# A change to a kernel

A Trainium2 kernel in raw Bass. Each change is traced through the code before it is run; then its result is given, and at the end why.

## The inputs

From the reference program:

~~~python
kernel_name = 'mk_dlrm_tower_d1_rec_r8_418a2e'
~~~

The reference program's inputs, by name, type and shape:

~~~text
dense_ctx: float32 [2048, 16]
ids: int32 [2048, 32]
tbl_0: float32 [1000, 16]
tbl_1: float32 [125000, 16]
tbl_2: float32 [12500, 16]
tbl_3: float32 [1000, 16]
tbl_4: float32 [1000, 16]
tbl_5: float32 [1250, 16]
tbl_6: float32 [125000, 16]
tbl_7: float32 [125000, 16]
tbl_8: float32 [12500, 16]
tbl_9: float32 [1000, 16]
tbl_10: float32 [125000, 16]
tbl_11: float32 [12500, 16]
tbl_12: float32 [1250, 16]
tbl_13: float32 [12500, 16]
tbl_14: float32 [1250, 16]
tbl_15: float32 [125000, 16]
tbl_16: float32 [1250, 16]
tbl_17: float32 [12500, 16]
tbl_18: float32 [1000, 16]
tbl_19: float32 [1250, 16]
tbl_20: float32 [1000, 16]
tbl_21: float32 [1000, 16]
tbl_22: float32 [12500, 16]
tbl_23: float32 [125000, 16]
tbl_24: float32 [12500, 16]
tbl_25: float32 [12500, 16]
tbl_26: float32 [125000, 16]
tbl_27: float32 [1000, 16]
tbl_28: float32 [12500, 16]
tbl_29: float32 [1250, 16]
tbl_30: float32 [1000, 16]
tbl_31: float32 [1250, 16]
W_top1: float32 [208, 512]
b_top1: float32 [512]
W_top2: float32 [512, 256]
b_top2: float32 [256]
W_top3: float32 [256, 1]
L0_rec_W0: float32 [32, 32, 64]
L0_rec_W1: float32 [32, 64, 64]
L0_rec_W2: float32 [32, 64, 64]
~~~

## The kernel

This version passes the check below.

~~~python
from contextlib import ExitStack
import concourse.bass as bass
from concourse import mybir
import numpy as np
ALU = mybir.AluOpType
ACT = mybir.ActivationFunctionType
AX_X = mybir.AxisListType.X
F32 = mybir.dt.float32
I32 = mybir.dt.int32
P = 128
FIELDS = 32
DIM = 16
K = 64
BATCH = 2048
Q = P // FIELDS
SB = 64
STEPS = BATCH // SB
COLS = SB * DIM
BLK = COLS // 2
XI = COLS // Q // DIM
TILES = BATCH // P
C0 = 5
CP = C0 - 1
CL = FIELDS * K // P
NT = CL // 2
NA = CP
POOL_CHUNK = NT - 1
CD = CL - 1
RING = 10
SP_QUADS, ACT_QUADS = (0, 1), (2, 3)
ALL_QUADS = 0, 2, 1, 3
H1, H2 = 512, 256
DENSE = 16
TOP = K + DENSE
GROUPS_L1 = [(0, 3), (3, 2), (5, 2), (8, 3), (11, 3), (14, 2)]
GROUPS_L2 = [(0, 2), (2, 3), (5, 2), (8, 3), (11, 1), (12, 2), (14, 2)]
GROUPS_LAST = [(0, 2), (2, 3), (5, 2), (8, 3), (11, 1), (12, 2), (14, 1), (15, 1)]
A_USED = CD - (NT - NA)
POOL_AFTER_L1, POOL_AFTER_L2 = 9, 11
POOL_AFTER_L1_OF_0, POOL_AFTER_L2_OF_0 = 1, 14
L0_AFTER = 3
L0_OF_1_AFTER = 10, 13
L0_OF_2_AFTER = 7
DVE_L0_OF_2_BEFORE = 2
GATHERED_BEFORE, THEN = 44, 4
LAST_GROUP = TILES // 2
MLP_AFTER = 5
BUSY_BETWEEN, BUSY_BEHIND = 2, 4
BUSY_AT_END = 2, 1
LAST_PAIR_AFTER = {1: 0, 9: 1}, {4: 2, 12: 3}
def mlp_part_of_turn(s):
    group, part = divmod(s - 4, 4)
    return (group, part) if s >= 4 and (group, part) != (0, 3) else None
def mlp_before(group):
    return 3 + 4 * (group - 1) if group > 0 else 0
def mlp_until(s):
    group, part = divmod(max(0, s - 4), 4)
    return 0 if s < 4 else 3 if (group, part) == (0, 3) else mlp_before(group) + part + 1
def tiles_of(group):
    return slice(max(0, 2 * group - 1), min(2 * group + 1, TILES))
def z_cols(t):
    return slice((t + 1) % 2 * P, ((t + 1) % 2 + 1) * P)
def gathers_before(s):
    return min(GATHERED_BEFORE + XI * s, XI * STEPS)
def sums_by_act(s):
    return s >= 4
def stored(s):
    return 32 * (s + 2)
def l0_by_dve(s):
    return min(2 * CP * (s + 1), 5 * CP)
def l0_by_pool(s):
    return CP * (s - 1) - CP // 2
def of_block(x, b):
    return x.rearrange("p (h b n) -> p b h n", h=2, b=2)[:, b]
def halves(acc):
    return acc.rearrange("p (h n) -> p h n", h=2)
def dve_slot(c):
    return c if c < POOL_CHUNK else c - 1
def dve_from(s, layer):
    if layer == 1:
        return max(0, 2 * CD * s - CD)
    return min(2 * CD * (s + 1), 2 * CD * STEPS - CD)
def pool_from(s, layer):
    if layer == 1:
        return max(0, 2 * s - 1)
    return min(2 * s + 2, 2 * STEPS - 1)
def build_kernel(nc, ids, table, first_row, dense_t, w0_mh, w0_hm, w1, w2, w_top1, b_top1, w_top2,
                 b_top2, w_top3, scratch, y):
    with ExitStack() as ctx:
        def sb(name, shape, dt=F32):
            return ctx.enter_context(nc.sbuf_tensor(name, shape, dt))
        def psum(name, shape, dt=F32):
            return ctx.enter_context(nc.psum_tensor(name, shape, dt))
        def sem(name):
            return ctx.enter_context(nc.semaphore(name))
        ids_s = sb("ids_s", [P, STEPS * XI], I32)
        first_s = sb("first_s", [P, 1], I32)
        x_rows = sb("x_rows", [P, 2, XI * DIM])
        spread = sb("spread", [P, 3, NT, COLS])
        q_tile = sb("q_tile", [P, COLS])
        p_dve = sb("p_dve", [P, RING, COLS])
        p_pool = sb("p_pool", [P, COLS])
        x_s = sb("x_s", [P, 2, COLS])
        p_l0 = sb("p_l0", [P, C0, COLS])
        out_l = sb("out_l", [P, 3, BLK])
        z = sb("z", [P, 2, 3, 2, SB // 2])
        z_all = sb("z_all", [P, 2, 2 * P])
        h1 = sb("h1", [P, H1 // P, 2 * P])
        h2 = h1[:, 0:H2 // P, :]
        y_row = h1[0:1, H2 // P, :]
        w0_b = sb("w0_b", [P, CP, K])
        w0_s = sb("w0_s", [P, C0, K])
        w1_s = sb("w1_s", [P, CL, K])
        w2_s = sb("w2_s", [P, CL, K])
        wt1 = sb("wt1", [P, 2, H1])
        wt2 = sb("wt2", [P, H1 // P, H2])
        small = sb("small", [P, (H1 + 2 * H2) // P])
        bt1, bt2, wt3 = small[:, 0:H1 // P], small[:, H1 // P:(H1 + H2) // P], small[:, (H1 + H2) // P:]
        acc0 = psum("acc0", [P, BLK])
        acc1 = [psum(f"acc1_{u}", [P, BLK]) for u in range(2)]
        acc2 = psum("acc2", [P, BLK])
        xa = psum("xa", [P, COLS])
        xb = psum("xb", [P, COLS])
        ids_loaded = sem("ids_loaded")
        ids_rest_loaded = sem("ids_rest_loaded")
        w_loaded = sem("w_loaded")
        ids_ready = sem("ids_ready")
        w0_ready = sem("w0_ready")
        gathered = [sem(f"gathered{u}") for u in range(2)]
        x_stored = sem("x_stored")
        half_stored_by_act = sem("half_stored_by_act")
        q_loaded = sem("q_loaded")
        half_gathered = [[sem(f"half{b}_of_step{s}_gathered") for b in range(2)] for s in range(2)]
        half_q_loaded = [[sem(f"half{b}_of_step{s}_q_loaded") for b in range(2)] for s in range(2)]
        half_a_loaded = [[sem(f"half{b}_of_step{s}_a_loaded") for b in range(2)] for s in range(2)]
        a_loaded = [sem(f"a_loaded{u}") for u in range(3)]
        b_loaded = [sem(f"b_loaded{u}") for u in range(3)]
        l0_made = sem("l0_made")
        l0_made_by_dve = sem("l0_made_by_dve")
        squares_made = sem("squares_made")
        l0_used = sem("l0_used")
        dve_made = sem("dve_made")
        dve_used = sem("dve_used")
        pool_made = sem("pool_made")
        pool_used = sem("pool_used")
        x1s_ready = sem("x1s_ready")
        x2s_ready = sem("x2s_ready")
        x1a_ready = sem("x1a_ready")
        x1b_ready = sem("x1b_ready")
        x2a_ready = sem("x2a_ready")
        x2b_ready = sem("x2b_ready")
        out_ready = [sem(f"out{n}_ready") for n in range(3)]
        z_made = [sem(f"z{n}_made") for n in range(3)]
        z_moved = sem("z_moved")
        dense_loaded = sem("dense_loaded")
        mlp_made = sem("mlp_made")
        mlp_done = sem("mlp_done")
        y_stored = sem("y_stored")
        CONSTS = [
            (w0_s[:], w0_mh.rearrange("(c p) k -> p c k", p=P)),
            (w0_b[:], w0_hm.rearrange("(c p) k -> p c k", p=P)),
            (w1_s[:], w1.rearrange("(c p) k -> p c k", p=P)),
            (w2_s[:], w2.rearrange("(c p) k -> p c k", p=P)),
            (wt2[:], w_top2.rearrange("(c p) n -> p c n", p=P)),
            (wt3, w_top3), (bt1, b_top1), (bt2, b_top2),
            (wt1[:, 0, :], w_top1[0:P]), (wt1[0:TOP, 1, :], w_top1[P:]),
        ]
        LOADED = 16 * len(CONSTS)
        FIRST_IDS = 2 * XI
        block = ctx.enter_context(nc.Block())
        def store_half_by(engine, s, b, signal):
            engine.wait_ge(half_gathered[s][b], 16 * XI // 2)
            n = XI // 2 * DIM
            for first in 0, FIELDS:
                dst = scratch[s, first:first + FIELDS, b * BLK:(b + 1) * BLK].rearrange(
                    "m (j n) -> m j n", j=Q)
                engine.dma_start(dst, x_rows[:, s, b * n:(b + 1) * n]).then_inc(signal, 16)
        def load_tiles_by(engine, s, first_tile, n, quads, signal):
            for q in quads:
                o = Q * first_tile + q + 1
                first = scratch[s, o:o + 1, :]
                src = bass.AP(first.tensor, first.offset, [[COLS, FIELDS], [Q * COLS, n], [1, COLS]])
                engine.dma_start(spread[q * FIELDS:(q + 1) * FIELDS, s % 3, first_tile:first_tile + n, :],
                                 src).then_inc(signal, 16)
        def load_half_by(engine, s, b, quads):
            cols = slice(b * BLK, (b + 1) * BLK)
            for q in quads:
                engine.dma_start(q_tile[q * FIELDS:(q + 1) * FIELDS, cols],
                                 scratch[s, 0:FIELDS, cols]).then_inc(half_q_loaded[s][b], 16)
            for i, n, signal in ((0, NA, half_a_loaded[s][0]),) if b == 0 else \
                    ((0, NA // 2, half_a_loaded[s][1]), (NA // 2, NA - NA // 2, a_loaded[s])):
                for q in quads:
                    o = Q * i + q + 1
                    first = scratch[s, o:o + 1, cols]
                    src = bass.AP(first.tensor, first.offset, [[COLS, FIELDS], [Q * COLS, n], [1, BLK]])
                    engine.dma_start(spread[q * FIELDS:(q + 1) * FIELDS, s, i:i + n, cols],
                                     src).then_inc(signal, 16)
        @block.sync
        def _(sp):
            def store_x(s):
                sp.wait_ge(gathered[s % 2], 16 * XI * (s // 2))
                for first in 0, FIELDS:
                    dst = scratch[s, first:first + FIELDS, :].rearrange("m (j n) -> (m j) n", j=Q)
                    sp.dma_start(dst, x_rows[:, s % 2, :]).then_inc(x_stored, 16)
            def load_half(s, b, quads):
                load_half_by(sp, s, b, quads)
            def load_a(s):
                if s >= 3:
                    sp.wait_ge(dve_made, dve_from(s - 3, 2) + A_USED)
                sp.wait_ge(x_stored, stored(s))
                load_tiles_by(sp, s, 0, NA, ALL_QUADS, a_loaded[s % 3])
            def load_b(s, quads):
                if s >= 3:
                    sp.wait_ge(dve_made, dve_from(s - 3, 2) + CD)
                    sp.wait_ge(pool_made, pool_from(s - 3, 2) + 1)
                load_tiles_by(sp, s, NA, NT - NA, quads, b_loaded[s % 3])
            def q_is_free(s):
                if s >= 1:
                    sp.wait_ge(l0_made_by_dve, l0_by_dve(s - 1))
                    sp.wait_ge(squares_made, 2 * s)
                if s >= 3:
                    sp.wait_ge(l0_made, l0_by_pool(s - 1))
            def load_q(s):
                q_is_free(s)
                for q in ALL_QUADS:
                    sp.dma_start(q_tile[q * FIELDS:(q + 1) * FIELDS, :],
                                 scratch[s, 0:FIELDS, :]).then_inc(q_loaded, 16)
            sp.dma_start(ids_s[:, 0:FIRST_IDS], ids[:, 0:FIRST_IDS]).then_inc(ids_loaded, 16)
            sp.dma_start(first_s[:], first_row).then_inc(ids_loaded, 16)
            sp.dma_start(ids_s[:, FIRST_IDS:], ids[:, FIRST_IDS:]).then_inc(ids_rest_loaded, 16)
            for dst, src in CONSTS:
                sp.dma_start(dst, src).then_inc(w_loaded, 16)
            for b in range(2):
                store_half_by(sp, 0, b, x_stored)
                sp.wait_ge(x_stored, 32 * (b + 1))
                load_half(0, b, SP_QUADS)
            load_b(0, SP_QUADS)
            store_half_by(sp, 1, 0, x_stored)
            sp.wait_ge(x_stored, 96)
            q_is_free(1)
            load_half(1, 0, ALL_QUADS)
            sp.wait_ge(half_stored_by_act, 32)
            load_half(1, 1, SP_QUADS)
            load_b(1, SP_QUADS)
            store_x(2)
            sp.wait_ge(x_stored, stored(2))
            load_q(2)
            load_a(2)
            for s in range(2, STEPS):
                load_b(s, ALL_QUADS)
                if s + 1 < STEPS:
                    store_x(s + 1)
                    load_a(s + 1)
                    load_q(s + 1)
        @block.gpsimd
        def _(pool):
            def gather(n):
                s, i = divmod(n, XI)
                if n == 0:
                    pool.wait_ge(ids_ready, 1)
                if n == FIRST_IDS:
                    pool.wait_ge(ids_ready, 2)
                if i == 0 and s >= 2:
                    pool.wait_ge(x_stored, stored(s - 2))
                if i == 0 and s == 3:
                    pool.wait_ge(half_stored_by_act, 32)
                nc.gpsimd.indirect_dma_start(
                    out=x_rows[:, s % 2, i * DIM:(i + 1) * DIM], out_offset=None, in_=table,
                    in_offset=bass.IndirectOffsetOnAxis(ap=ids_s[:, n:n + 1], axis=0),
                ).then_inc(half_gathered[s][i * 2 // XI] if s < 2 else gathered[s % 2], 16)
            def first_layer_products(s):
                pool.wait_ge(q_loaded, 16 * Q * (s - 1))
                pool.wait_ge(a_loaded[s % 3], 16 * Q * (s // 3 + 1))
                pool.wait_ge(l0_used, 2 * s)
                if s == 2:
                    pool.wait_ge(l0_made_by_dve, l0_by_dve(2))
                q = q_tile[:].rearrange("p (o n) -> p o n", o=1).broadcast_to([P, 2, COLS])
                for c in (0, 2) if s > 2 else (2,):
                    nc.gpsimd.tensor_tensor(p_l0[:, c:c + 2, :], spread[:, s % 3, c:c + 2, :],
                                            q, ALU.mult).then_inc(l0_made, 2)
            def product(s, layer):
                n = pool_from(s, layer)
                pool.wait_ge(x1s_ready if layer == 1 else x2s_ready, s + 1)
                if layer == 1:
                    pool.wait_ge(b_loaded[s % 3], 16 * Q * (s // 3 + 1))
                if n > 0:
                    pool.wait_ge(pool_used, n)
                nc.gpsimd.tensor_tensor(p_pool[:], spread[:, s % 3, POOL_CHUNK, :], x_s[:, layer - 1, :],
                                        ALU.mult).then_inc(pool_made, 1)
            def gathers(first, end):
                for n in range(min(first, XI * STEPS), min(end, XI * STEPS)):
                    gather(n)
            gathers(0, 3 * XI)
            product(0, 1)
            gathers(3 * XI, 3 * XI + THEN)
            product(1, 1)
            gathers(3 * XI + THEN, gathers_before(1) + THEN)
            for s in range(1, STEPS):
                n = gathers_before(s)
                if s + 1 < STEPS:
                    first_layer_products(s + 1)
                if s > 1:
                    gathers(n, n + THEN)
                product(s - 1, 2)
                gathers(n + THEN, n + 2 * THEN if s > 1 else n + 3 * THEN)
                if s + 1 < STEPS:
                    product(s + 1, 1)
                gathers(n + 2 * THEN if s > 1 else n + 3 * THEN, n + XI)
            product(STEPS - 1, 2)
        @block.scalar
        def _(act):
            def relu_a(acc, signal):
                for b in range(2):
                    for to in 0, K:
                        last = nc.scalar.activation(of_block(xa[to:to + K, :], b),
                                                    halves(acc[b * K:(b + 1) * K, :]), ACT.Relu)
                last.then_inc(signal, 1)
            def relu_b(acc, signal):
                for b in range(2):
                    lo, hi = acc[b * K:b * K + FIELDS, :], acc[b * K + FIELDS:(b + 1) * K, :]
                    for q in range(Q):
                        last = nc.scalar.activation(of_block(xb[q * FIELDS:(q + 1) * FIELDS, :], b),
                                                    halves(hi if q % 2 == 0 else lo), ACT.Relu)
                last.then_inc(signal, 1)
            def relu_s(acc, layer, signal):
                for b in range(2):
                    for to in 0, K:
                        last = nc.scalar.activation(of_block(x_s[to:to + K, layer - 1, :], b),
                                                    halves(acc[b * K:(b + 1) * K, :]), ACT.Relu)
                last.then_inc(signal, 1)
            def squares(s):
                act.wait_ge(q_loaded, 16 * Q * (s - 1))
                act.wait_ge(l0_used, 2 * s)
                nc.scalar.activation(p_l0[:, CP, :], q_tile[:], ACT.Square).then_inc(squares_made, 2)
            def half_squares(s, b):
                act.wait_ge(half_q_loaded[s][b], 16 * Q)
                if s > 0:
                    act.wait_ge(l0_used, 2 * s)
                cols = slice(b * BLK, (b + 1) * BLK)
                nc.scalar.activation(p_l0[:, CP, cols], q_tile[:, cols], ACT.Square).then_inc(squares_made, 1)
            def x1_a(s):
                if s == 1:
                    act.wait_ge(dve_made, POOL_CHUNK)
                if s >= 2:
                    act.wait_ge(dve_made, dve_from(s - 2, 2) + POOL_CHUNK)
                act.wait_ge(l0_used, 2 * (s + 1))
                relu_a(acc0, x1a_ready)
            def x1_s(s):
                if s > 0:
                    act.wait_ge(pool_made, pool_from(s - 1, 1) + 1)
                relu_s(acc0, 1, x1s_ready)
            def out_0(s):
                if s > 0:
                    act.wait_ge(z_made[0], s)
                nc.scalar.activation(out_l[:, 0, :], acc0[:], ACT.Relu).then_inc(out_ready[0], 1)
            def sums_0(s, part):
                act.wait_ge(out_ready[0], s + 1)
                if part == 0 and s % 2 == 0:
                    act.wait_ge(z_moved, s // 2 - 1)
                for i in range(part * SB // 4, (part + 1) * SB // 4):
                    cols = out_l[:, 0, i * DIM:(i + 1) * DIM]
                    last = nc.scalar.activation(cols, cols, ACT.Relu,
                                                accum_out=z[:, s // 2 % 2, 0, s % 2, i:i + 1])
                if part == 1:
                    last.then_inc(z_made[0], 1)
            def x1_b(s):
                if s == 1:
                    act.wait_ge(dve_made, CD)
                if s >= 2:
                    act.wait_ge(dve_made, dve_from(s - 2, 2) + CD)
                relu_b(acc0, x1b_ready)
            def x2_a(s):
                act.wait_ge(dve_used, dve_from(s, 1) + CD)
                if s == 0:
                    act.wait_ge(pool_used, 1)
                if s + 1 < STEPS:
                    act.wait_ge(dve_made, dve_from(s + 1, 1) + POOL_CHUNK)
                else:
                    act.wait_ge(dve_made, dve_from(s - 1, 2) + POOL_CHUNK)
                relu_a(acc1[s % 2], x2a_ready)
            def x2_b(s):
                if s + 1 < STEPS:
                    act.wait_ge(dve_made, dve_from(s + 1, 1) + CD)
                else:
                    act.wait_ge(dve_made, dve_from(s - 1, 2) + CD)
                relu_b(acc1[s % 2], x2b_ready)
            def x2_s(s):
                if s > 0:
                    act.wait_ge(pool_made, pool_from(s - 1, 2) + 1)
                relu_s(acc1[s % 2], 2, x2s_ready)
            def out_1(s):
                if s > 0:
                    act.wait_ge(z_made[1], s)
                nc.scalar.activation(out_l[:, 1, :], acc1[s % 2][:], ACT.Relu).then_inc(out_ready[1], 1)
            def out_2(s):
                act.wait_ge(dve_used, dve_from(s, 2) + CD)
                if s > 0:
                    act.wait_ge(z_made[2], s)
                nc.scalar.activation(out_l[:, 2, :], acc2[:], ACT.Relu).then_inc(out_ready[2], 1)
            def move_sums(t, to, k, n):
                to_cols = z_all[to:to + K, k, z_cols(t)].rearrange("p (u h b i) -> p b u h i",
                                                                  u=2, h=2, b=2)
                for b in range(2):
                    last = nc.scalar.activation(
                        to_cols[:, b], z[b * K:(b + 1) * K, t % 2, n].rearrange("p u (h i) -> p u h i", h=2),
                        ACT.Copy)
                return last
            def move_z01(t):
                act.wait_ge(z_made[0], 2 * (t + 1))
                move_sums(t, 0, 0, 0)
                act.wait_ge(z_made[1], 2 * (t + 1))
                move_sums(t, K, 0, 1)
            def move_z2(t):
                act.wait_ge(z_made[2], 2 * (t + 1))
                move_sums(t, 0, 1, 2).then_inc(z_moved, 1)
            def load_dense(group):
                tiles = tiles_of(group)
                first, last = z_cols(tiles.start), z_cols(tiles.stop - 1)
                act.dma_start(z_all[K:TOP, 1, first.start:last.stop],
                              dense_t[:, tiles.start * P:tiles.stop * P]).then_inc(dense_loaded, 16)
            def evict(group, part, h, chunks, bias, n_cols):
                act.wait_ge(mlp_made, mlp_before(group) + part + 1)
                for i, n in enumerate(chunks):
                    last = nc.scalar.activation(h[:, n, 0:n_cols], acc0[:, i * n_cols:(i + 1) * n_cols], ACT.Relu,
                                                bias=bias[:, n:n + 1])
                last.then_inc(mlp_done, 1)
            def store_y(group, part, n_cols):
                n = mlp_before(group) + part + 1
                act.wait_ge(mlp_made, n)
                nc.scalar.activation(y_row[:, 0:n_cols], acc0[0:1, 0:n_cols], ACT.Copy).then_inc(mlp_done, 1)
                act.wait_ge(mlp_done, n)
                tiles = tiles_of(group)
                act.dma_start(y[:, tiles.start * P:tiles.stop * P], y_row[:, 0:n_cols]).then_inc(y_stored, 16)
            def mlp_pair(group, part):
                if part == 0:
                    evict(group, 0, h1, (0, 1), bt1, 2 * P)
                elif part == 1:
                    act.wait_ge(y_stored, 16 * group)
                    evict(group, 1, h1, (2, 3), bt1, 2 * P)
                    load_dense(group + 1)
                elif part == 2:
                    evict(group, 2, h2, (0, 1), bt2, 2 * P)
                else:
                    store_y(group, 3, 2 * P)
            def mlp_single(group, part):
                if part == 0:
                    if group > 0:
                        act.wait_ge(y_stored, 16 * group)
                    evict(group, 0, h1, range(H1 // P), bt1, P)
                    if group < LAST_GROUP:
                        load_dense(group + 1)
                elif part == 1:
                    evict(group, 1, h2, range(H2 // P), bt2, P)
                else:
                    store_y(group, 2, P)
            load_dense(0)
            for b in range(2):
                act.wait_ge(x_stored, 32 * (b + 1))
                load_half_by(act, 0, b, ACT_QUADS)
                if b == 1:
                    load_tiles_by(act, 0, NA, NT - NA, ACT_QUADS, b_loaded[0])
                half_squares(0, b)
            act.wait_ge(w_loaded, LOADED)
            x1_a(0)
            x1_s(0)
            out_0(0)
            for s in range(STEPS):
                x1_b(s)
                if s >= 2:
                    out_2(s - 2)
                if s >= 1:
                    x2_a(s - 1)
                if sums_by_act(s):
                    sums_0(s, 0)
                if s == 0:
                    store_half_by(act, 1, 1, half_stored_by_act)
                    half_squares(1, 0)
                    act.wait_ge(half_stored_by_act, 32)
                    load_half_by(act, 1, 1, ACT_QUADS)
                    load_tiles_by(act, 1, NA, NT - NA, ACT_QUADS, b_loaded[1])
                    half_squares(1, 1)
                if s > 1 and s + 1 < STEPS:
                    squares(s + 1)
                if mlp_part_of_turn(s):
                    group, part = mlp_part_of_turn(s)
                    (mlp_pair if group > 0 else mlp_single)(group, part)
                if s == STEPS - 1:
                    move_z01(TILES - 2)
                    move_z2(TILES - 2)
                if s >= 1:
                    x2_b(s - 1)
                if s == STEPS - 1:
                    mlp_pair(LAST_GROUP - 1, 0)
                if s == 1:
                    squares(2)
                if s >= 1:
                    x2_s(s - 1)
                    out_1(s - 1)
                if sums_by_act(s) and s + 1 < STEPS:
                    sums_0(s, 1)
                if s % 2 == 1 and 3 <= s < STEPS - 1:
                    move_z01(s // 2 - 1)
                    move_z2(s // 2 - 1)
                if s + 1 < STEPS:
                    x1_a(s + 1)
                    x1_s(s + 1)
                    out_0(s + 1)
            x2_a(STEPS - 1)
            mlp_pair(LAST_GROUP - 1, 1)
            out_2(STEPS - 2)
            x2_b(STEPS - 1)
            x2_s(STEPS - 1)
            mlp_pair(LAST_GROUP - 1, 2)
            out_1(STEPS - 1)
            sums_0(STEPS - 1, 1)
            mlp_pair(LAST_GROUP - 1, 3)
            move_z01(TILES - 1)
            out_2(STEPS - 1)
            move_z2(TILES - 1)
            for part in range(3):
                mlp_single(LAST_GROUP, part)
            act.wait_ge(y_stored, 16 * (LAST_GROUP + 1))
        @block.vector
        def _(dve):
            def over(x, n):
                return x.rearrange("p (o n) -> p o n", o=1).broadcast_to([P, n, x.shape[1]])
            def products(s, layer, c, n):
                i = dve_from(s, layer) + dve_slot(c)
                if i + n > RING:
                    dve.wait_ge(dve_used, i + n - RING)
                to, tile = i % RING, c % NT
                x = xa if c < NT else xb
                nc.vector.tensor_tensor(p_dve[:, to:to + n, :], spread[:, s % 3, tile:tile + n, :],
                                        over(x[:], n), ALU.mult).then_inc(dve_made, n)
            def layer1(s, c, n):
                if c == 0:
                    dve.wait_ge(x1a_ready, s + 1)
                    dve.wait_ge(a_loaded[s % 3], 16 * Q * (s // 3 + 1))
                if c <= NA < c + n:
                    dve.wait_ge(b_loaded[s % 3], 16 * Q * (s // 3 + 1))
                if c == NT:
                    dve.wait_ge(x1b_ready, s + 1)
                products(s, 1, c, n)
            def layer2(s, c, n):
                if c == 0:
                    dve.wait_ge(x2a_ready, s + 1)
                if c == NT:
                    dve.wait_ge(x2b_ready, s + 1)
                products(s, 2, c, n)
            def sums(s, n):
                if s % 2 == 0 and s >= 4:
                    dve.wait_ge(z_moved, s // 2 - 1)
                dve.wait_ge(out_ready[n], s + 1)
                nc.vector.reduce_sum(z[:, s // 2 % 2, n, s % 2, :],
                                     out_l[:, n, :].rearrange("p (i d) -> p i d", d=DIM),
                                     AX_X).then_inc(z_made[n], 1)
            def first_layer_half(s, b, first, n):
                dve.wait_ge(half_q_loaded[s][b], 16 * Q)
                if b == 0:
                    dve.wait_ge(half_a_loaded[s][0], 16 * Q)
                elif first == 0:
                    dve.wait_ge(half_a_loaded[s][1], 16 * Q)
                else:
                    dve.wait_ge(a_loaded[s], 16 * Q)
                if s > 0:
                    dve.wait_ge(l0_used, 2 * s)
                cols = slice(b * BLK, (b + 1) * BLK)
                nc.vector.tensor_tensor(p_l0[:, first:first + n, cols], spread[:, s, first:first + n, cols],
                                        over(q_tile[:, cols], n), ALU.mult).then_inc(l0_made_by_dve, n)
            def first_layer_of_2():
                dve.wait_ge(q_loaded, 16 * Q)
                dve.wait_ge(a_loaded[2], 16 * Q)
                dve.wait_ge(l0_used, 4)
                n = CP // 2
                nc.vector.tensor_tensor(p_l0[:, 0:n, :], spread[:, 2, 0:n, :],
                                        over(q_tile[:], n), ALU.mult).then_inc(l0_made_by_dve, 2 * n)
            dve.wait_ge(ids_loaded, 32)
            nc.vector.tensor_tensor(ids_s[:, 0:FIRST_IDS], ids_s[:, 0:FIRST_IDS],
                                    first_s[:].broadcast_to([P, FIRST_IDS]), ALU.add).then_inc(ids_ready, 1)
            dve.wait_ge(ids_rest_loaded, 16)
            nc.vector.tensor_tensor(ids_s[:, FIRST_IDS:], ids_s[:, FIRST_IDS:],
                                    first_s[:].broadcast_to([P, STEPS * XI - FIRST_IDS]),
                                    ALU.add).then_inc(ids_ready, 1)
            dve.wait_ge(w_loaded, LOADED)
            for part in (w0_s[:, 0:CP - 1, :], w0_b[:, 0:CP - 1, :]), \
                    (w0_s[0:K, CP - 1, :], w0_b[0:K, CP - 1, :]), \
                    (w0_s[K:P - FIELDS, CP - 1, :], w0_b[K:P - FIELDS, CP - 1, :]):
                nc.vector.tensor_tensor(part[0], part[0], part[1], ALU.add).then_inc(w0_ready, 1)
            first_layer_half(0, 0, 0, CP)
            first_layer_half(0, 1, 0, CP // 2)
            first_layer_half(0, 1, CP // 2, CP // 2)
            for s in range(STEPS):
                for c, n in GROUPS_L1:
                    if c == NT:
                        if not sums_by_act(s):
                            sums(s, 0)
                        if s >= 2:
                            sums(s - 2, 1)
                    if s == 0 and c == L0_OF_1_AFTER[0] + 1:
                        first_layer_half(1, 0, 0, CP)
                    if s == 0 and c == L0_OF_1_AFTER[1] + 1:
                        first_layer_half(1, 1, 0, CP // 2)
                        first_layer_half(1, 1, CP // 2, CP // 2)
                    layer1(s, c, n)
                if s >= 2:
                    sums(s - 2, 2)
                if s >= 1:
                    for c, n in GROUPS_L2:
                        if s == 1 and c == DVE_L0_OF_2_BEFORE:
                            first_layer_of_2()
                        layer2(s - 1, c, n)
            for c, n in GROUPS_LAST:
                if c == NT:
                    sums(STEPS - 2, 1)
                    sums(STEPS - 2, 2)
                if c == CL - 2:
                    sums(STEPS - 1, 1)
                layer2(STEPS - 1, c, n)
            sums(STEPS - 1, 2)
        @block.tensor
        def _(pe):
            def contract(acc, w, prod, start, stop):
                for b in range(2):
                    last = nc.tensor.matmul(halves(acc[b * K:(b + 1) * K, :]), w, of_block(prod, b),
                                            start=start, stop=stop)
                return last
            def layer0(s, evictions):
                if evictions > 0:
                    pe.wait_ge(mlp_done, evictions)
                pe.wait_ge(x1b_ready, s)
                pe.wait_ge(out_ready[0], s)
                for c in CP, *range(CP):
                    if c == CP:
                        pe.wait_ge(squares_made, 2 * (s + 1))
                    elif s == 2 and c < CP // 2:
                        pe.wait_ge(l0_made_by_dve, l0_by_dve(2))
                    else:
                        pe.wait_ge(l0_made, l0_by_pool(s) - CP + c + 1)
                    last = contract(acc0, w0_s[:, c, :], p_l0[:, c, :], c == CP, c == CP - 1)
                last.then_inc(l0_used, 2)
            def layer0_half(s, h):
                if s > 0 and h == 0:
                    pe.wait_ge(x1b_ready, s)
                    pe.wait_ge(out_ready[0], s)
                for c in CP, *range(CP):
                    if c == CP:
                        pe.wait_ge(squares_made, 2 * s + h + 1)
                    else:
                        pe.wait_ge(l0_made_by_dve, 2 * CP * s + CP * h + c + 1)
                    for b in range(2):
                        last = nc.tensor.matmul(halves(acc0[b * K:(b + 1) * K, :])[:, h], w0_s[:, c, :],
                                                of_block(p_l0[:, c, :], b)[:, h],
                                                start=c == CP, stop=c == CP - 1)
                last.then_inc(l0_used, 1)
            def keep_busy(acc, n):
                for _ in range(n):
                    nc.tensor.matmul(acc[0:K, :], w1_s[:, 0, :],
                                     wt2[:, 0:BLK // H2, :].rearrange("p k n -> p (k n)"), start=True, stop=True)
            def pool_chunk(s, stop):
                pe.wait_ge(pool_made, pool_from(s, 1) + 1)
                contract(acc1[s % 2], w1_s[:, POOL_CHUNK, :], p_pool[:], False, stop
                         ).then_inc(pool_used, 1)
            def layer1(s, c):
                if c == 0 and s >= 2:
                    pe.wait_ge(out_ready[1], s - 1)
                if c != POOL_CHUNK:
                    i = dve_from(s, 1) + dve_slot(c)
                    pe.wait_ge(dve_made, i + 1)
                    contract(acc1[s % 2], w1_s[:, c, :], p_dve[:, i % RING, :], c == 0,
                             c == CL - 1 and s > 0).then_inc(dve_used, 1)
                if s == 1 and c == POOL_AFTER_L1_OF_0:
                    pool_chunk(0, True)
                if s > 0 and c == POOL_AFTER_L1:
                    pool_chunk(s, False)
            def layer2(s, c):
                if c == 0 and s > 0:
                    pe.wait_ge(out_ready[2], s)
                if c != POOL_CHUNK:
                    i = dve_from(s, 2) + dve_slot(c)
                    pe.wait_ge(dve_made, i + 1)
                    contract(acc2, w2_s[:, c, :], p_dve[:, i % RING, :], c == 0, c == CL - 1
                             ).then_inc(dve_used, 1)
                if c == (POOL_AFTER_L2 if s > 0 else POOL_AFTER_L2_OF_0):
                    pe.wait_ge(pool_made, pool_from(s, 2) + 1)
                    contract(acc2, w2_s[:, POOL_CHUNK, :], p_pool[:], False, False
                             ).then_inc(pool_used, 1)
            def acc0_is_free(step, evictions):
                pe.wait_ge(x1b_ready, step + 1)
                pe.wait_ge(out_ready[0], step + 1)
                if evictions > 0:
                    pe.wait_ge(mlp_done, evictions)
            def blocks(out, terms):
                for i, (w, x) in enumerate(terms):
                    for b in range(2):
                        last = nc.tensor.matmul(out[b * K:(b + 1) * K, :], w[:, b * K:(b + 1) * K], x,
                                                start=i == 0, stop=i == len(terms) - 1)
                return last
            def last_layer(n_cols):
                for k in range(H2 // P):
                    last = nc.tensor.matmul(acc0[0:1, 0:n_cols], wt3[:, k:k + 1], h2[:, k, 0:n_cols],
                                            start=(k == 0), stop=(k == H2 // P - 1))
                return last
            def z_is_there(group):
                pe.wait_ge(z_moved, tiles_of(group).stop)
                pe.wait_ge(dense_loaded, 16 * (group + 1))
            def mlp_pair(step, group, part):
                if part < 2:
                    z_is_there(group)
                acc0_is_free(step, mlp_before(group) + part)
                for n in range(2):
                    out = acc0[:, n * 2 * P:(n + 1) * 2 * P]
                    if part < 2:
                        cols = slice((2 * part + n) * P, (2 * part + n + 1) * P)
                        last = blocks(out, ((wt1[:, 0, cols], z_all[:, 0, :]),
                                            (wt1[0:TOP, 1, cols], z_all[0:TOP, 1, :])))
                    elif part == 2:
                        last = blocks(out, [(wt2[:, k, n * P:(n + 1) * P], h1[:, k, :])
                                            for k in range(H1 // P)])
                if part == 3:
                    last = last_layer(2 * P)
                last.then_inc(mlp_made, 1)
            def mlp_single(step, group, part):
                t = tiles_of(group).start
                if part == 0:
                    z_is_there(group)
                acc0_is_free(step, mlp_before(group) + part)
                if part == 0:
                    for n in range(H1 // P):
                        cols = slice(n * P, (n + 1) * P)
                        nc.tensor.matmul(acc0[:, cols], wt1[:, 0, cols], z_all[:, 0, z_cols(t)],
                                         start=True, stop=False)
                        last = nc.tensor.matmul(acc0[:, cols], wt1[0:TOP, 1, cols], z_all[0:TOP, 1, z_cols(t)],
                                                start=False, stop=True)
                elif part == 1:
                    for n in range(H2 // P):
                        cols = slice(n * P, (n + 1) * P)
                        for k in range(H1 // P):
                            last = nc.tensor.matmul(acc0[:, cols], wt2[:, k, cols], h1[:, k, 0:P],
                                                    start=(k == 0), stop=(k == H1 // P - 1))
                else:
                    last = last_layer(P)
                last.then_inc(mlp_made, 1)
            pe.wait_ge(w_loaded, LOADED)
            pe.wait_ge(w0_ready, 3)
            layer0_half(0, 0)
            keep_busy(acc2, BUSY_BETWEEN)
            layer0_half(0, 1)
            keep_busy(acc2, BUSY_BEHIND)
            for s in range(STEPS):
                for c in range(CL):
                    layer1(s, c)
                    if c == MLP_AFTER and mlp_part_of_turn(s):
                        group, part = mlp_part_of_turn(s)
                        (mlp_pair if group > 0 else mlp_single)(s, group, part)
                    if s == 0 and c in L0_OF_1_AFTER:
                        layer0_half(1, L0_OF_1_AFTER.index(c))
                if s > 0:
                    for c in range(CL):
                        layer2(s - 1, c)
                        if c == (L0_AFTER if s > 1 else L0_OF_2_AFTER) and s + 1 < STEPS:
                            layer0(s + 1, mlp_until(s))
                        if s + 1 == STEPS and c in LAST_PAIR_AFTER[0]:
                            mlp_pair(s, LAST_GROUP - 1, LAST_PAIR_AFTER[0][c])
            for c in range(CL):
                layer2(STEPS - 1, c)
                if c in LAST_PAIR_AFTER[1]:
                    mlp_pair(STEPS - 1, LAST_GROUP - 1, LAST_PAIR_AFTER[1][c])
            pe.wait_ge(out_ready[1], STEPS)
            keep_busy(acc1[0], BUSY_AT_END[0])
            mlp_single(STEPS - 1, LAST_GROUP, 0)
            keep_busy(acc1[0], BUSY_AT_END[1])
            mlp_single(STEPS - 1, LAST_GROUP, 1)
            mlp_single(STEPS - 1, LAST_GROUP, 2)
def pairs():
    delta, m = np.divmod(np.arange(CP * P), FIELDS)
    m = np.concatenate([m, np.arange(FIELDS)])
    return m, (m + np.concatenate([delta + 1, np.zeros(FIELDS, int)])) % FIELDS
def layer_rows():
    c, p = np.divmod(np.arange(CL * P), P)
    m = (p % FIELDS + Q * (c % NT) + p // FIELDS + 1) % FIELDS
    h = (p + FIELDS * (c // NT)) % K
    return m * K + h
def kernel(**inputs):
    import concourse.bacc as bacc
    from concourse.bass_utils import run_bass_kernel_spmd
    raw = {k: np.asarray(v) for k, v in inputs.items()}
    m, h = pairs()
    w0 = raw["L0_rec_W0"]
    w0_mh = np.zeros((C0 * P, K), np.float32)
    w0_mh[:len(m)] = w0[m, h]
    tables = [raw[f"tbl_{f}"] for f in range(FIELDS)]
    starts = np.cumsum([0] + [len(t) for t in tables[:-1]]).astype(np.int32)
    ids = raw["ids"].reshape(STEPS, Q, XI, FIELDS).transpose(3, 1, 0, 2).reshape(P, STEPS, XI)
    ids_of_halves = raw["ids"][:2 * SB].reshape(2, 2, Q, XI // 2, FIELDS).transpose(4, 2, 0, 1, 3)
    arrays = dict(
        ids=np.concatenate([ids_of_halves.reshape(P, 2, XI), ids[:, 2:]], axis=1).reshape(P, STEPS * XI),
        table=np.concatenate(tables), first_row=np.repeat(starts, Q)[:, None],
        dense_t=raw["dense_ctx"].T, w0_mh=w0_mh, w0_hm=w0[h, m][:CP * P],
        w1=raw["L0_rec_W1"].reshape(FIELDS * K, K)[layer_rows()],
        w2=raw["L0_rec_W2"].reshape(FIELDS * K, K)[layer_rows()],
        w_top1=raw["W_top1"], b_top1=raw["b_top1"].reshape(H1 // P, P).T,
        w_top2=raw["W_top2"], b_top2=raw["b_top2"].reshape(H2 // P, P).T,
        w_top3=raw["W_top3"].reshape(H2 // P, P).T,
    )
    arrays = {f"in_{k}": np.ascontiguousarray(v) for k, v in arrays.items()}
    nc = bacc.Bacc("TRN2", target_bir_lowering=False, num_devices=1)
    aps = {k[3:]: nc.dram_tensor(k, v.shape, mybir.dt.from_np(v.dtype), kind="ExternalInput").ap()
           for k, v in arrays.items()}
    y = nc.dram_tensor("y", (1, BATCH), F32, kind="ExternalOutput").ap()
    scratch = nc.dram_tensor("x0_of_steps", (STEPS, 2 * FIELDS, COLS), F32, kind="Internal").ap()
    build_kernel(nc, scratch=scratch, y=y, **aps)
    result = run_bass_kernel_spmd(nc, [arrays], core_ids=[0])
    return result.results[0]["y"].reshape(BATCH, 1)
~~~

## The check

Each version is built for the chip and then run in the instruction-level simulator with its race detector on. The run must end, and the outputs must be finite and agree with the reference within bounds. A version can fail by a data race, a semaphore race, a deadlock, NaN or inf, wrong values, a read of memory that it has not written, or a refusal by the build. The simulator fills memory that was never written with NaN and refuses most reads of bytes that still belong to an earlier tile.

## Change 1, to the kernel above

~~~diff
--- before.py
+++ after.py
@@ -64,6 +64,14 @@
     return min(GATHERED_BEFORE + XI * s, XI * STEPS)
 def sums_by_act(s):
     return s >= 4
+def copied(s, layer):
+    return s > 1 or layer == 2 and s > 0
+def sums_1_by_act(s):
+    return 2 <= s < STEPS - 2
+def sums_1_until(s):
+    return min(max(0, s - 1), STEPS - 4)
+def sums_1_by_dve(s):
+    return s + 1 - sums_1_until(s)
 def stored(s):
     return 32 * (s + 2)
 def l0_by_dve(s):
@@ -151,6 +159,7 @@
         x2b_ready = sem("x2b_ready")
         out_ready = [sem(f"out{n}_ready") for n in range(3)]
         z_made = [sem(f"z{n}_made") for n in range(3)]
+        z1_made_by_act = sem("z1_made_by_act")
         z_moved = sem("z_moved")
         dense_loaded = sem("dense_loaded")
         mlp_made = sem("mlp_made")
@@ -328,6 +337,14 @@
                         last = nc.scalar.activation(of_block(x_s[to:to + K, layer - 1, :], b),
                                                     halves(acc[b * K:(b + 1) * K, :]), ACT.Relu)
                 last.then_inc(signal, 1)
+            def copy_a(layer):
+                return nc.scalar.activation(xa[:], x_s[:, layer - 1, :], ACT.Copy)
+            def copy_b(layer):
+                for q in range(Q):
+                    of = (q + 1) % Q * FIELDS
+                    last = nc.scalar.activation(xb[q * FIELDS:(q + 1) * FIELDS, :],
+                                                x_s[of:of + FIELDS, layer - 1, :], ACT.Copy)
+                return last
             def squares(s):
                 act.wait_ge(q_loaded, 16 * Q * (s - 1))
                 act.wait_ge(l0_used, 2 * s)
@@ -343,9 +360,15 @@
                     act.wait_ge(dve_made, POOL_CHUNK)
                 if s >= 2:
                     act.wait_ge(dve_made, dve_from(s - 2, 2) + POOL_CHUNK)
+                if copied(s, 1):
+                    act.wait_ge(x1s_ready, s + 1)
+                    copy_a(1).then_inc(x1a_ready, 1)
+                else:
+                    act.wait_ge(l0_used, 2 * (s + 1))
+                    relu_a(acc0, x1a_ready)
+            def x1_s(s):
                 act.wait_ge(l0_used, 2 * (s + 1))
-                relu_a(acc0, x1a_ready)
-            def x1_s(s):
+                act.wait_ge(x1b_ready, s)
                 if s > 0:
                     act.wait_ge(pool_made, pool_from(s - 1, 1) + 1)
                 relu_s(acc0, 1, x1s_ready)
@@ -363,34 +386,60 @@
                                                 accum_out=z[:, s // 2 % 2, 0, s % 2, i:i + 1])
                 if part == 1:
                     last.then_inc(z_made[0], 1)
+            def sums_1(s):
+                act.wait_ge(out_ready[1], s + 1)
+                if s % 2 == 0 and s >= 4:
+                    act.wait_ge(z_moved, s // 2 - 1)
+                for i in range(SB // 2):
+                    cols = out_l[:, 1, i * DIM:(i + 1) * DIM]
+                    last = nc.scalar.activation(cols, cols, ACT.Relu,
+                                                accum_out=z[:, s // 2 % 2, 1, s % 2, i:i + 1])
+                last.then_inc(z1_made_by_act, 1)
             def x1_b(s):
                 if s == 1:
                     act.wait_ge(dve_made, CD)
                 if s >= 2:
                     act.wait_ge(dve_made, dve_from(s - 2, 2) + CD)
-                relu_b(acc0, x1b_ready)
-            def x2_a(s):
+                if copied(s, 1):
+                    copy_b(1).then_inc(x1b_ready, 1)
+                else:
+                    relu_b(acc0, x1b_ready)
+            def layer1_is_done(s):
                 act.wait_ge(dve_used, dve_from(s, 1) + CD)
                 if s == 0:
                     act.wait_ge(pool_used, 1)
+            def x2_a(s):
+                if not copied(s, 2):
+                    layer1_is_done(s)
                 if s + 1 < STEPS:
                     act.wait_ge(dve_made, dve_from(s + 1, 1) + POOL_CHUNK)
                 else:
                     act.wait_ge(dve_made, dve_from(s - 1, 2) + POOL_CHUNK)
-                relu_a(acc1[s % 2], x2a_ready)
+                if copied(s, 2):
+                    act.wait_ge(x2s_ready, s + 1)
+                    copy_a(2).then_inc(x2a_ready, 1)
+                else:
+                    relu_a(acc1[s % 2], x2a_ready)
             def x2_b(s):
                 if s + 1 < STEPS:
                     act.wait_ge(dve_made, dve_from(s + 1, 1) + CD)
                 else:
                     act.wait_ge(dve_made, dve_from(s - 1, 2) + CD)
-                relu_b(acc1[s % 2], x2b_ready)
+                if copied(s, 2):
+                    copy_b(2).then_inc(x2b_ready, 1)
+                else:
+                    relu_b(acc1[s % 2], x2b_ready)
             def x2_s(s):
+                layer1_is_done(s)
+                act.wait_ge(x2b_ready, s)
                 if s > 0:
                     act.wait_ge(pool_made, pool_from(s - 1, 2) + 1)
                 relu_s(acc1[s % 2], 2, x2s_ready)
             def out_1(s):
                 if s > 0:
-                    act.wait_ge(z_made[1], s)
+                    act.wait_ge(z_made[1], sums_1_by_dve(s - 1))
+                if sums_1_until(s - 1) > 0:
+                    act.wait_ge(z1_made_by_act, sums_1_until(s - 1))
                 nc.scalar.activation(out_l[:, 1, :], acc1[s % 2][:], ACT.Relu).then_inc(out_ready[1], 1)
             def out_2(s):
                 act.wait_ge(dve_used, dve_from(s, 2) + CD)
@@ -408,7 +457,9 @@
             def move_z01(t):
                 act.wait_ge(z_made[0], 2 * (t + 1))
                 move_sums(t, 0, 0, 0)
-                act.wait_ge(z_made[1], 2 * (t + 1))
+                act.wait_ge(z_made[1], sums_1_by_dve(2 * t + 1))
+                if t > 0:
+                    act.wait_ge(z1_made_by_act, sums_1_until(2 * t + 1))
                 move_sums(t, K, 0, 1)
             def move_z2(t):
                 act.wait_ge(z_made[2], 2 * (t + 1))
@@ -466,6 +517,10 @@
             out_0(0)
             for s in range(STEPS):
                 x1_b(s)
+                if s >= 1 and copied(s - 1, 2):
+                    x2_s(s - 1)
+                if sums_1_by_act(s - 2):
+                    sums_1(s - 2)
                 if s >= 2:
                     out_2(s - 2)
                 if s >= 1:
@@ -494,22 +549,27 @@
                 if s == 1:
                     squares(2)
                 if s >= 1:
-                    x2_s(s - 1)
+                    if not copied(s - 1, 2):
+                        x2_s(s - 1)
                     out_1(s - 1)
                 if sums_by_act(s) and s + 1 < STEPS:
                     sums_0(s, 1)
                 if s % 2 == 1 and 3 <= s < STEPS - 1:
                     move_z01(s // 2 - 1)
                     move_z2(s // 2 - 1)
-                if s + 1 < STEPS:
+                if s + 1 < STEPS and copied(s + 1, 1):
+                    x1_s(s + 1)
+                    out_0(s + 1)
+                    x1_a(s + 1)
+                elif s + 1 < STEPS:
                     x1_a(s + 1)
                     x1_s(s + 1)
                     out_0(s + 1)
+            x2_s(STEPS - 1)
             x2_a(STEPS - 1)
             mlp_pair(LAST_GROUP - 1, 1)
             out_2(STEPS - 2)
             x2_b(STEPS - 1)
-            x2_s(STEPS - 1)
             mlp_pair(LAST_GROUP - 1, 2)
             out_1(STEPS - 1)
             sums_0(STEPS - 1, 1)
@@ -594,7 +654,7 @@
                     if c == NT:
                         if not sums_by_act(s):
                             sums(s, 0)
-                        if s >= 2:
+                        if s >= 2 and not sums_1_by_act(s - 2):
                             sums(s - 2, 1)
                     if s == 0 and c == L0_OF_1_AFTER[0] + 1:
                         first_layer_half(1, 0, 0, CP)
@@ -624,11 +684,15 @@
                     last = nc.tensor.matmul(halves(acc[b * K:(b + 1) * K, :]), w, of_block(prod, b),
                                             start=start, stop=stop)
                 return last
+            def x1_is_read(s):
+                pe.wait_ge(x1s_ready, s + 1)
+                pe.wait_ge(out_ready[0], s + 1)
+                if not copied(s, 1):
+                    pe.wait_ge(x1b_ready, s + 1)
             def layer0(s, evictions):
                 if evictions > 0:
                     pe.wait_ge(mlp_done, evictions)
-                pe.wait_ge(x1b_ready, s)
-                pe.wait_ge(out_ready[0], s)
+                x1_is_read(s - 1)
                 for c in CP, *range(CP):
                     if c == CP:
                         pe.wait_ge(squares_made, 2 * (s + 1))
@@ -685,8 +749,7 @@
                     contract(acc2, w2_s[:, POOL_CHUNK, :], p_pool[:], False, False
                              ).then_inc(pool_used, 1)
             def acc0_is_free(step, evictions):
-                pe.wait_ge(x1b_ready, step + 1)
-                pe.wait_ge(out_ready[0], step + 1)
+                x1_is_read(step)
                 if evictions > 0:
                     pe.wait_ge(mlp_done, evictions)
             def blocks(out, terms):
~~~

### Trace

1. Hunks in order.
- Helpers: `copied(s,1)` holds for s≥2, `copied(s,2)` for s≥1. `sums_1_by_act` holds for 2..29. New counts `sums_1_until`, `sums_1_by_dve`.
- New semaphore `z1_made_by_act`.
- `copy_a`, `copy_b`: ScalarE copies `x_s` (SBUF) to `xa`, `xb` (PSUM, [128,1024] fp32, two banks each).
- `x1_a`, `x1_s`: new waits on `x1s_ready`, `l0_used`, `x1b_ready`.
- `sums_1` on ScalarE: `out_l[:,1]`, `z[..,1,..]`.
- `x1_b`, `x2_a`, `x2_b`, `x2_s`, `out_1`, `move_z01`: copies and changed waits.
- ScalarE loop and tail reordered.
- VectorE drops `sums(s-2,1)` for steps 2..29.
- TensorE `x1_is_read` replaces two wait pairs.

2. Copy values. `relu_s` writes partitions 0:64 and 64:128 with the layout `relu_a` gave `xa`, so `copy_a` is the same data. `relu_b` puts hi in q=0,2 and lo in q=1,3. `x_s` quadrants are lo,hi,lo,hi, and `of=(q+1)%4*32` gives 32,64,96,0, that is hi,lo,hi,lo. They agree. Starts are multiples of 32 with 32 partitions, and the PSUM write is fp32. One ScalarE instruction now spans two banks, 1024 elements. The Trainium skill, "ScalarE: Activation LUTs", gives a PSUM free dim of up to 4K, so the size is legal.

3. `x_s` layer 1, reads after writes on ScalarE. `copy_a(1)` has `act.wait_ge(x1s_ready, s + 1)`. `copy_b(1)` of s comes later in the same stream, behind that wait. First copied step: `x1_s(2)`, `out_0(2)`, `x1_a(2)` at the end of turn 1, where `x1s_ready` reaches 3. Overwrite: `x1_s(s)` waits `x1b_ready >= s`, raised by the last instruction of `copy_b(1)` of s-1, which was issued after `copy_a(1)` of s-1. `x1_s(0)` waits `l0_used>=2`, already met, and `x1b_ready>=0`.

4. `x_s` layer 2. Turn 1: `x2_a(0)` (relu, with `layer1_is_done(0)`), `x2_b(0)`, `x2_s(0)`. Turn 2: `x2_s(1)` waits `x2b_ready>=1`, met in turn 1. Then `x2_a(1)` waits `x2s_ready>=2`. Tail: `x2_s(31)` waits `x2b_ready>=31`, raised by `x2_b(30)` in turn 31. The read of `acc1` stays behind `layer1_is_done`, now in `x2_s`, and `out_1(s-1)` follows it in the stream.

5. Can the earlier `x2_s(s-1)` deadlock? In turn s it waits `pool_made >= pool_from(s-2,2)+1`. The pool order is P(0,1), P(1,1), P(0,2), P(2,1), P(1,2). For s=2 the count is 3, that is P(0,2). That product needs `x2s_ready>=1` (turn 1) and `pool_used>=2` from `pool_chunk(1)` in TensorE turn 1. It sits behind `first_layer_products(2)` and gathers that need nothing from ScalarE's turn 2. In general P(s-2,2) is consumed by TensorE in turn s-1's layer2, before `layer1(s)`, and it needs only `x2_s(s-2)` from the earlier turn. `layer1_is_done(s-1)` is TensorE turn s-1. No cycle forms. `x1_s(s+1)` keeps its `pool_made` wait, and its `l0_used` wait stood at that point before, in `x1_a`.

6. `xa`, `xb` against VectorE. The `dve_made` waits are unchanged and still come before each write. In `x1_a(s+1)`, `dve_from(s-1,2)+7` covers layer2(s-1) chunks 0..6. `x2_a(s-1)` waits for layer1(s) chunks 0..6. The `xb` waits cover `+CD`. The banks of `xa` and `xb` are separate.

7. `acc0` reuse. The readers for step s≥2 are `relu_s` and `out_0`, then the mlp evictions. `x1_is_read` waits `x1s_ready` and `out_ready[0]` at s+1. `layer0(2)` calls `x1_is_read(1)`, which is not copied, so `x1b_ready>=2` stays and covers `relu_a` before it. `layer0_half(1,·)` keeps its own waits. TensorE `mlp` parts in turn s (s≥4) may now start while `copy_b(1)` runs, but that copy touches `x_s` and `xb`, not `acc0`. The dropped `x1b_ready` wait also ordered other ScalarE work before it. `out_0(s)` comes after `move_z`, `evict` and `store_y` of turn s-1, so `out_ready[0]` still orders those, and `mlp_done` covers the evictions.

8. Counts. `sums_1_until(s)`: s=0,1→0, 2→1, 29→28, 30,31→28. This is the number of ScalarE sums among steps ≤ s. `sums_1_by_dve`: 0→1, 1→2, 2..29→2, 30→3, 31→4. VectorE sums steps 0, 1 (turns 2, 3), then 30 and 31 in the last groups, so `z_made[1]` ends at 4. ScalarE runs `sums_1(2..29)` in turns 4..31, 28 increments.

9. `out_1(s)` overwriting `out_l[:,1]`. `out_1(3)` in turn 4 waits `z1_made_by_act>=1`, raised by `sums_1(2)` earlier in turn 4. `out_1(30)` in turn 31 waits 28, after `sums_1(29)`. `out_1(31)` waits `z_made[1]>=3`, from `sums(30,1)` at c=8 of the last groups. That needs `out_ready[1]>=31` and `x2a_ready>=32`, both issued earlier. `out_1(2)` waits `z_made[1]>=2` in turn 3, the same value as before.

10. `sums_1(s)` in turn s+2. `out_ready[1]>=s+1` came in turn s+1. It overwrites `z[:, s//2%2, 1, s%2]`, last read by `move_z01(s//2-2)`. For s=4 (turn 6): `z_moved>=1`, raised in turn 3. For s=28 (turn 30): 13, with t=12 moved in turn 27. For s=2 and 3, slot 1 has no earlier reader. Odd s follows the even wait in the stream. The shape is 32 columns of 16, which is BLK=512, and each accumulator column is written once.

11. `move_z01(t)` in turn 2t+3 needs the sums of steps 2t and 2t+1. t=0: `z_made[1]>=2`. t=1 (turn 5): `z1_made_by_act>=2`, and `sums_1(3)` ran at the start of turn 5. t=14 (turn 31): 28, after `sums_1(29)`. t=15: `z_made[1]>=4` and 28. Every value is reached before its wait or by VectorE independently.

12. Did the removed `sums(s-2,1)` carry waits VectorE needed? It held `z_moved >= (s-2)//2-1` and `out_ready[1]`. `sums(s-2,2)` repeats the `z_moved` wait and has its own `out_ready[2]`. `sums(30,1)` writes `z[:,1,1,0]` behind `z_moved>=14`. `sums(31,1)` follows it. The earlier writer of those bytes is `sums_1(26)`, which precedes `move_z01(13)`, so `z_moved>=14` covers it.

13. `acc1[s%2]` reuse: `layer1(s,0)` waits `out_ready[1]>=s-1`, and `out_1(s-2)` is now the last reader, after `x2_s(s-2)`. `out_2(s-2)` waits for layer2(s-2) of turn s-1, unaffected by the two blocks placed before it. One edge remains: `copy_b(1)` of s writes `xb` after `copy_b(2)` of s-2. The wait `dve_from(s-2,2)+CD` follows VectorE's `x2b_ready` wait, so it is ordered. Likewise `x2_b(s-1)` follows `x1b_ready` through layer1(s).

14. Weighing. No wait is left unmet, and each new read has a semaphore behind its writer. The riskiest new accesses are `copy_b` reading `x_s` with no wait of its own, closed by `act.wait_ge(x1s_ready, s + 1)` and `act.wait_ge(x2s_ready, s + 1)` earlier in the stream, and TensorE rewriting `acc0`, closed by `x1_is_read`. What remains is a small chance of a refusal of the two-bank PSUM write or of a missed ordering. The forecast is a pass.

Verdict before the run: it passes the check (chance of passing: 80 in 100).

### Result

The version passed the check.

## Why change 1 passed

A near version failed with a data race:

~~~text
RaceCondition: Single-core race (core 0)
WRITE(x_s) without proper synchronization with prior op READ(x_s) which is Activation instruction #2663, but this WRITE is only synchronized with Activation instructions through #2662.
Prior Instruction I-6112 : ACT Activation wait:S[dve_made]>=930 out=[dt.float32@xb_set:[[1024, 32], [1, 1024]]] in=[dt.float32@x_s_set+66560:[[2048, 32], [1, 1024]], 0, 1, 0] func=ActivationFunctionType.Copy 
Current Instruction I-6124 : ACT Activation wait:S[pool_made]>=63 out=[dt.float32@x_s_set+1024:[[2048, 64], [512, 2], [1, 256]]] in=[dt.float32@acc1_1_set:[[512, 64], [1, 512]], 0, 1, 0] func=ActivationFunctionType.Relu 
~~~

From that version to this one:

~~~diff
--- before.py
+++ after.py
@@ -369,4 +369,5 @@
             def x1_s(s):
                 act.wait_ge(l0_used, 2 * (s + 1))
+                act.wait_ge(x1b_ready, s)
                 if s > 0:
                     act.wait_ge(pool_made, pool_from(s - 1, 1) + 1)
@@ -431,4 +432,5 @@
             def x2_s(s):
                 layer1_is_done(s)
+                act.wait_ge(x2b_ready, s)
                 if s > 0:
                     act.wait_ge(pool_made, pool_from(s - 1, 2) + 1)
~~~

The weak place was `x_s`. Before the change ScalarE only wrote it and GpSimd read it. Now `copy_a` and `copy_b` read it on ScalarE, and the next `relu_s` overwrites it on the same engine.

The deciding rule comes from the message: a write must be synchronized with the prior read, even when both are Activation instructions. The near version's write was synchronized only through #2662, while the read was #2663.

I-6112 writes 32 partitions of `xb` from `x_s_set+66560`, which is 32·2048+1024: partition 32, layer 2, so `copy_b(2)` at q=0. Its wait 930 is `dve_from(31,1)+CD`, so it belongs to `x2_b(30)`. I-6124 writes `x_s_set+1024` from `acc1_1` behind `pool_made>=63`, which is `pool_from(30,2)+1`: the tail's `x2_s(STEPS - 1)`.

`act.wait_ge(x2b_ready, s)` closes it, with 31 raised by the last copy of `x2_b(30)`. `act.wait_ge(x1b_ready, s)` in `x1_s` states the same order for layer 1, where by the code `x2_b(s-2)`, earlier in the same turn, already waits for the VectorE products of layer1(s-1) that follow `x1b_ready>=s`; a version without that line alone is not run. The Trainium skill, "VectorE: DVE Perf Modes", measures stale same-engine reads after writes, not this write after a read, so harm on the chip is not settled.

The trace in hindsight. Step 4 decided it: "`x2_s(31)` waits `x2b_ready>=31`, raised by `x2_b(30)` in turn 31" is exactly the pair I-6112 and I-6124. Step 3 checked the layer 1 twin.

Step 2 is off in one remark: a ScalarE instruction does not only "now" span two banks. `of_block` takes 256 columns from each 512-column half, so every `relu_a` and `relu_b` write to `xa` and `xb` already reached both banks; only the 1024 elements in one run are new. Step 14's doubt about a two-bank write was therefore already answered by the kernel above. 

Step 14 ranked the reads of `x_s` and the reuse of `acc0` as riskiest; the near version shows the overwrite of `x_s` was the live risk. The result settles that the build accepts the 1024-element ScalarE write to `xa` and `xb` and that the race detector finds no missed ordering. It settles nothing about the chip.

To carry over. When a raw Bass change makes an engine read an SBUF buffer that the same engine later overwrites, check that the overwrite comes behind a wait that covers the last of those reads, or an explicit drain. Check it in the tail after the loop too, where the read and the overwrite stand closest.
